# A change to a kernel

A Trainium2 kernel in raw Bass. Each change is traced through the code before it is run; then its result is given, and at the end why.

## The inputs

The reference program's inputs, by name, type and shape:

~~~text
L0_attn_x: float32 [8, 512, 128]
L0_attn_wq: float32 [128, 128]
L0_attn_wk: float32 [128, 128]
L0_attn_wv: float32 [128, 128]
L0_attn_wo: float32 [128, 128]
L0_ffn_Wg: float32 [8, 128]
L0_ffn_W1: float32 [8, 352, 128]
L0_ffn_W2: float32 [8, 128, 352]
L0_ffn_W3: float32 [8, 352, 128]
L1_attn_Wq: float32 [128, 128]
L1_attn_Wk: float32 [128, 128]
L1_attn_Wv: float32 [128, 128]
L1_attn_lambda_params: float32 [4]
L1_attn_g1: float32 [128]
L1_attn_g2: float32 [8]
L1_attn_g3: float32 [128]
L1_attn_W1: float32 [128, 128]
L1_attn_W2: float32 [128, 128]
L1_ffn_router_w: float32 [160, 128]
L1_ffn_expert_bias: float32 [160]
L1_ffn_w_gate: float32 [160, 64, 128]
L1_ffn_w_down: float32 [160, 128, 64]
L1_ffn_w_gate_shared: float32 [64, 128]
L1_ffn_w_down_shared: float32 [128, 64]
~~~

## The kernel

This version passes the check below. Parts that the changes do not touch are left out, as marked.

~~~python
import concourse.bass as bass
from concourse import mybir
from contextlib import ExitStack
import numpy as np
F32 = mybir.dt.float32
BF16 = mybir.dt.bfloat16
I32, U32 = mybir.dt.int32, mybir.dt.uint32
ALU = mybir.AluOpType
ACT = mybir.ActivationFunctionType
AX = mybir.AxisListType
P = 128
D = 128
NB = 8
L = 512
T = L // P
H = 16
HD = D // H
HA = HD + 1
E0, HID0 = 8, 352
U0 = E0 * HID0 // P
E1, INTER = 160, 64
TOPK1 = 8
LAG = 2
RH = 3
TILES = E1 + NB * L * TOPK1 // P
Q = 4
GROUPS = 2 * -(-TILES // (2 * Q * NB))
NG = GROUPS * NB
NJ = NG * Q
# ... lines 30 to 35 left out
PER_BATCH = dict(
# ... lines 37 to 41 left out
    lg1a_ready=1, lg1b_ready=1, probs_ready=1, chosen_ready=1, rank_ps=1, ranka_read=1, rankb_read=1, run_ready=1,
    places_ready=1, idx_ready=1,
    g_ps=U0, up_ps=U0, b_ps=U0, silu_ready=U0, hu_ready=U0, hw_ready=U0, down_done=U0 - 1, acc_done=1,
# ... lines 45 to 60 stand in the diff
        self.readers = {}
    def value(self, name, count):
        if self.reg is None:
            return count
        return (self.reg - self.first) * self.sems[name][1] + count
    def next(self, name, by=1):
        self.count[name] += by
        for names in self.readers.values():
            if name in names:
                names.remove(name)
        return self.sems[name][0], self.value(name, self.count[name])
    def lag(self, name, by):
        c = self.count[name] + 1 - by
        return None if c <= 0 and self.reg is None else (self.sems[name][0], self.value(name, c))
    def bank(self, bank):
        return [self.next(n) for n in list(self.readers.pop(bank, []))]
    def loop(self, reg, first):
        self.reg, self.first, self.entry = reg, first, dict(self.count)
    def loop_end(self, trips):
        for n, (_, per) in self.sems.items():
            got = self.count[n] - self.entry[n]
            assert got in (0, per), f"{n}: {got} events in the loop's body, {per} declared"
            self.count[n] += got * (trips - 1)
        self.reg = None
# ... lines 85 to 90 left out
    for at, name in ((0, "qkv0"), (1, "rope"), (3, "qk_T"), (4, "qkT_copy"), (6, "scores_a"), (7, "mask_a"),
                     (9, "scores_b"), (10, "mask_b"), (11, "av"), (12, "o_norm"), (14, "o_T"), (14, "oT_copy")):
        STEPS.setdefault(31 + 13 * t + at, []).append((name, t))
RES = {"res_silu", "res_gate", "res_T", "res_add", "res_norm", "res_r1", "xn1_T", "xn1T_copy", "router1", "probs1",
       "topk1a", "topk1b", "rank", "place_a", "place_b", "place_c", "scatter"}
STEPS1 = {0: [("a1_T", T - 1), "a1T_copy"], 1: ["ffh1", "gelu1", "xg"], 2: ["ffo1", "s1"], 3: ["shared_up"],
          4: ["shared_down"]}
for t in range(T):
    if t:
        STEPS1.setdefault(3 * t + 1, []).append(("mix1c", t - 1))
        STEPS1.setdefault(3 * t + 2, []).append(("a1_T", t - 1))
    for at, name in ((1, "qkv1"), (1, "elu1"), (2, "mix1a"), (3, "mix1b")):
# ... lines 103 to 112 stand in the diff
    with ctx:
        def sb(name, shape, dt=F32):
            return ctx.enter_context(nc.sbuf_tensor(name, shape, dt))
        def dram(name, shape, dt=F32):
            return nc.dram_tensor(name, shape, dt, kind="Internal").ap()
        w1_0, w3_0 = sb("w1_0", [P, U0 * P]), sb("w3_0", [P, U0 * P])
        w2_0 = sb("w2_0", [P, U0, D])
        wg_1 = sb("wg_1", [P, E1 * INTER])
# ... lines 121 to 126 left out
        before, onesb = sb("before", [P, P], BF16), sb("onesb", [P, P], BF16)
# ... lines 128 to 131 left out
        neg_half, pause, ppause = sb("neg_half", [P, H]), sb("pause", [P, 1]), sb("ppause", [P, 1])
        xs, xn0, xn0Tn, xn0T = sb("xs", [P, T, D]), sb("xn0", [P, T, D]), sb("xn0Tn", [P, L]), sb("xn0T", [P, L])
# ... lines 134 to 139 left out
        qkT, qm, att = sb("qkT", [P, 2 * P]), sb("qm", [P, 4, P]), sb("att", [P, 4, 4 * P])
# ... lines 141 to 143 left out
        sT0n, sT0, gT, pT = sb("sT0n", [P, L]), sb("sT0", [P, L]), sb("gT", [P, L]), sb("pT", [P, L])
        hs, hw = sb("hs", [P, 2, L]), sb("hw", [P, RH, L])
        xr, x1n, xn1, xn1Tn = sb("xr", [P, T, D]), sb("x1n", [P, T, D]), sb("xn1", [P, T, D]), sb("xn1Tn", [P, L])
        ms1, r1, r1all, s8, s8all = sb("ms1", [P, T]), sb("r1", [P, T]), sb("r1all", [P, NB, T]), sb("s8", [P, T]), sb("s8all", [P, NB, T])
        pp = sb("pp", [P, 2, T, E1])
        place, pr = pp[:, 0, :, :], pp[:, 1, :, :]
        m8, p8 = sb("m8", [P, T, 8]), sb("p8", [P, T, 8])
        idxy = sb("idxy", [P, NB + 1, T * 8], U32)
        idx = sb("idx", [P, T * 8], U32)
        pr2 = attf[:, 0:T * E1].rearrange("p (t e) -> p t e", t=T)
        chosen = attf[:, T * E1:T * E1 * 3 // 2].bitcast(BF16).rearrange("p (t e) -> p t e", t=T)
        run, runn = sb("run", [P, E1]), sb("runn", [P, E1])
        pages, pagesn, new = sb("pages", [P, E1]), sb("pagesn", [P, E1]), sb("new", [P, E1])
        pagesi, ones1 = sb("pagesi", [P, E1], I32), sb("ones1", [P, E1])
        given = sb("given", [P, E1])
        shift, shiftn, dshift = sb("shift", [P, E1]), sb("shiftn", [P, E1]), sb("dshift", [P, E1])
# ... lines 160 to 167 stand in the diff
        mn1, mxq1, ex1, qk1, v1, qc1 = rA, rB, rr, qk, sb("v1", [P, D]), sb("qc1", [P, D])
        prodA = attf[:, 0:HD * D].rearrange("p (e d h) -> p e d h", e=HD, d=HD)
# ... lines 170 to 183 stand in the diff
        x1_d, s1_d, sh_d = dram("x1_d", (NB, P, T, D)), dram("s1_d", (NB, P, T, D)), dram("sh_d", (NB, P, T, D))
        xn1T_d, pp_d = dram("xn1T_d", (NB, P, L)), dram("pp_d", (NB, P, 2, T, E1))
        ps = {n: ctx.enter_context(nc.psum_tensor(n, [P, 512], F32)) for n in ("G0", "G1", "B", "V", "ACC", "U", "X0", "X1")}
        G, B, V = [ps["G0"], ps["G1"]], ps["B"], ps["V"]
        ACC, U, X0, X1 = ps["ACC"], ps["U"], ps["X0"], ps["X1"]
        sems = {n: (ctx.enter_context(nc.semaphore(n)), LINKS.get(n, per)) for n, per in PER_BATCH.items()}
        sem = {n: s for n, (s, _) in sems.items()}
        loaded = {n: ctx.enter_context(nc.semaphore(f"{n}_loaded")) for n in ("small", "f0", "w1", "zeros", "tab")}
        once = {n: ctx.enter_context(nc.semaphore(n)) for n in ("const_ready", "zero_ready", "coef_in", "coef_exp", "half_in", "half_ps",
# ... lines 193 to 198 left out
        out_v = out.rearrange("(b t p) d -> b p t d", b=NB, p=P)
        block = ctx.enter_context(nc.Block())
        def layer0(seen, fori, f0):
            f0(-1, False, {"pre"})
            f0(0, True, {"pre"})
            f0(1, True, {"res", "pre"})
            f0(2, True, {"res", "pre"})
            with fori(3, NB - 1) as g:
                seen.loop(g, 3)
                f0(g, True, {"res", "pre"})
# ... lines 209 to 222 stand in the diff
        def settled(eng, seen, name, by=1):
            if seen.count[name]:
                eng.wait_ge(sem[name], seen.value(name, seen.count[name]))
            seen.next(name, by)
        @block.sync
        def _(sp):
            seen = Seen(sems)
            def load(dst, src, name):
                sp.dma_start(dst, src).then_inc(sem[name], 16)
            load(xs[:], x_v[0], "x_loaded")
            load(xr[:], x_v[0], "xr_loaded")
            for t, n in small:
                sp.dma_start(t[:], a[n]).then_inc(loaded["small"], 16)
            for t, n in ((w1_0, "w1_0"), (w3_0, "w3_0"), (w2_0, "w2_0")):
                sp.dma_start(t[:], a[n]).then_inc(loaded["f0"], 16)
            sp.wait_ge(once["zero_ready"], 1)
            sp.dma_start(rows.rearrange("(p j r) d -> p j (r d)", p=P, r=T), x1n[:].rearrange("p t d -> p (t d)").unsqueeze(1).broadcast_to([P, NJ // T, L]))\
                .then_inc(loaded["zeros"], 16)
            for t, n in ((wg_1, "wg_1"), (wd_1, "wd_1"), (wgs, "wgs"), (wds, "wds")):
                sp.dma_start(t[:], a[n]).then_inc(loaded["w1"], 16)
            def f0(b, units, want, more_x=True):
                if "res" in want:
                    sp.wait_ge(*seen.next("x1_ready"))
                    load(x1_d[b - 1], x1n[:], "x1_stored")
                    if not (isinstance(b, int) and b >= NB):
                        load(xr[:], x_v[b], "xr_loaded")
                if "pre" in want:
                    sp.wait_ge(*seen.next("xn0_ready"))
                    if more_x:
                        load(xs[:], x_v[b + 2], "x_loaded")
                if "res" in want:
                    sp.wait_ge(*seen.next("xn1T_ready"))
                    load(xn1T_d[b - 1], xn1Tn[:], "xn1T_stored")
                    sp.wait_ge(*seen.next("places_ready"))
# ... lines 257 to 261 left out
            with sp.Fori(3, NB - 2) as g:
                seen.loop(g, 3)
                f0(g, True, {"res", "pre"})
                seen.loop_end(NB - 5)
            f0(NB - 2, True, {"res", "pre"}, more_x=False)
            f0(NB - 1, True, {"res"})
            f0(NB, False, {"res"})
# ... lines 269 to 276 stand in the diff
            sp.wait_ge(sem["xn1T_stored"], 16 * NB)
            sp.wait_ge(sem["pp_stored"], 16 * NB)
            rows_v = rows.rearrange("(g q p) d -> g p q d", q=Q, p=P)
            def load_rows(n, par):
                done(sp, "xt_ps", n - 2)
                load(xg[:, par, :, :], rows_v[n], f"rows{par}_loaded")
            y_v = y_d.rearrange("(g q p) d -> g p q d", q=Q, p=P)
            def store_y(n, par):
# ... lines 285 to 291 stand in the diff
                        settled(sp, seen, "xg_ready")
                        settled(sp, seen, "sg_ps")
                        load(xin[:], xn1T_d[b], "xin_loaded")
                    load_rows(n, u % 2)
                    if not (isinstance(b, int) and n < LAGY):
                        store_y(n - LAGY, (u - LAGY) % 2)
# ... lines 298 to 322 stand in the diff
            def reuse(bank):
                for s, v in seen.bank(bank):
                    pe.wait_ge(s, v)
            def transposes(bank, src, name):
                for t in range(T):
                    last = nc.tensor.transpose(ps[bank][:, t * P:(t + 1) * P], src(t), ident[:])
                last.then_inc(sem[name], 1)
# ... lines 330 to 334 left out
            def s_router0(t):
                pe.wait_ge(*seen.next("xn0T_ready"))
                reuse("X1")
                for t in range(T):
                    last = nc.tensor.matmul(X1[:, t * E0:(t + 1) * E0], xn0Tn[:, t * P:(t + 1) * P], wr0[:], start=True, stop=True)
                last.then_inc(sem["lg0_ps"], 1)
                seen.readers["X1"] = ["e0_in"]
            def s_cw0_T(t):
# ... lines 343 to 345 left out
                for t in range(T):
                    last = nc.tensor.transpose(xb[0:3 * E0, t * P:(t + 1) * P],
                                               cwp0[:, t, :, :].rearrange("p a e -> p (a e)"), identb[:])
                last.then_inc(sem["cw0T_ps"], 1)
# ... lines 350 to 384 left out
            def s_av(t):
# ... lines 386 to 390 left out
                for h in range(H):
                    last = nc.tensor.matmul(V[:, h * HA:(h + 1) * HA], att[:, h // 4, (h % 4) * P:(h % 4 + 1) * P], vaug[:, h, :],
# ... lines 393 to 415 left out
            def s_router1(t):
# ... lines 417 to 419 left out
                for t in range(T):
                    bank = (X0, V)[t // 2]
                    last = nc.tensor.matmul(bank[:, (t % 2) * E1:(t % 2 + 1) * E1], xn1Tn[:, t * P:(t + 1) * P], wr1[:],
# ... lines 423 to 425 left out
            def s_rank(t):
# ... lines 427 to 434 left out
                for t in range(T):
                    last = nc.tensor.matmul(V[:, 0:E1], onesb[:], chosen[:, t, :], start=(t == 0), stop=(t == T - 1))
# ... lines 437 to 455 left out
            def s_shared_down(t):
                pe.wait_ge(*seen.next("sg_ready"))
                reuse("X1")
                for t in range(T):
                    last = nc.tensor.matmul(X1[:, t * P:(t + 1) * P], sg[0:INTER, t * P:(t + 1) * P], wds[:], start=True, stop=True)
# ... lines 461 to 467 left out
            def s_ffo1(t):
                pe.wait_ge(*seen.next("gl_ready"))
                reuse("X0")
                for t in range(T):
                    last = nc.tensor.matmul(X0[:, t * P:(t + 1) * P], gl[:, t * P:(t + 1) * P], wf2[:], start=True, stop=True)
                last.then_inc(sem["o1_ps"], 1)
                seen.readers["X0"] = ["s1_ready"]
            steps = {n[2:]: f for n, f in locals().items() if n.startswith("s_")}
            def others(table, u, want):
                for name, t in beside(table, u, want):
                    if name in steps:
                        steps[name](t)
            def f0(b, units, want):
                if isinstance(b, int) and b == 0:
                    pe.wait_ge(loaded["f0"], 48)
                if units:
                    pe.wait_ge(*seen.next("rot_ready"))
                for s in range(4 * (U0 + LAG)):
                    u, part = divmod(s, 4)
                    if units and u < U0 and part == 0:
# ... lines 488 to 490 left out
                        nc.tensor.matmul(G[u % 2][:, :], w1_0[:, u * P:(u + 1) * P], xn0T[:], start=True, stop=True).then_inc(sem["g_ps"], 1)
                        seen.next("g_ps")
                    if units and u < U0 and part == 1:
# ... lines 494 to 496 left out
                        nc.tensor.matmul(U[:, :], w3_0[:, u * P:(u + 1) * P], xn0T[:], start=True, stop=True).then_inc(sem["up_ps"], 1)
# ... lines 498 to 514 left out
            pe.wait_ge(loaded["small"], 16 * len(small))
            pe.wait_ge(once["const_ready"], 1)
            layer0(seen, pe.Fori, f0)
            pe.wait_ge(once["half_in"], 1)
            for bank in ("X0", "X1", "V"):
                reuse(bank)
            for k in range(JB):
                last = nc.tensor.matmul(X0[:, k * P:(k + 1) * P], parj[:, k:k + 1].broadcast_to([P, P]), ident[:], start=True, stop=True)
# ... lines 523 to 533 stand in the diff
                def has(k):
                    return k in stages and not (isinstance(b, int) and b == 0 and u < k)
                if has(0):
                    pe.wait_ge(sem[f"rows{u % 2}_loaded"], (b * (GROUPS // 2) + u // 2 + 1) * 16)
                    done(pe, "xt_ready", n - 1)
                    for q in range(Q):
                        last = nc.tensor.transpose(G[0][:, q * P:(q + 1) * P], xg[:, u % 2, q, :], ident[:])
                    last.then_inc(sem["xt_ps"], 1)
                if has(1):
                    done(pe, "xt_ready", n - 1)
                    done(pe, "gt_ready", n - 2)
                    at = columns(0, n - 1, (E1 - 1) * INTER)
                    for q in range(Q):
                        last = nc.tensor.matmul(B[:, q * INTER:(q + 1) * INTER], xgTt[:, q * P:(q + 1) * P],
                                                wg_1[:, bass.ds(at[q], INTER)], start=True, stop=True)
                    last.then_inc(sem["gt_ps"], 1)
                if has(2):
                    done(pe, "gt_ready", n - 2)
                    done(pe, "ht_ready", n - 3)
                    for q in range(Q):
                        last = nc.tensor.transpose(V[:, q * P:(q + 1) * P], h1d[:, q, :, :].rearrange("p a i -> p (a i)"), ident[:])
                    last.then_inc(sem["ht_ps"], 1)
                if has(3):
                    done(pe, "ht_ready", n - 3)
                    done(pe, "y_ready", n - 4)
                    at = columns(1, n - 3, (E1 // 2 - 1) * D)
                    for q in range(Q):
# ... lines 561 to 575 stand in the diff
            def copy(dst, src, after, name):
                if after:
                    act.wait_ge(*seen.next(after))
                nc.scalar.activation(dst, src, ACT.Copy).then_inc(sem[name], 1)
            def s_xn0T_copy(t):
                settled(act, seen, "rot_ready")
# ... lines 582 to 598 left out
            def s_res_silu(t):
                act.wait_ge(*seen.next("acc_done"))
                nc.scalar.activation(gT[:], ACC[:, :], ACT.Silu).then_inc(sem["gT0_ready"], 1)
# ... lines 602 to 604 left out
            def s_probs1(t):
                act.wait_ge(*seen.next("lg1a_ready"))
                act.wait_ge(*seen.next("lg1b_ready"))
                nc.scalar.activation(pr, place, ACT.Sigmoid).then_inc(sem["probs_ready"], 1)
# ... lines 609 to 613 left out
            def s_shared_up(t):
                act.wait_ge(*seen.next("sg_ps"))
                nc.scalar.activation(sg[0:INTER, :], U[0:INTER, :], ACT.Silu).then_inc(sem["sg_ready"], 1)
            def s_shared_down(t):
                act.wait_ge(*seen.next("sh_ps"))
                settled(act, seen, "sh_stored", 16)
                nc.scalar.activation(shb[:], X1[:, :].rearrange("p (t d) -> p t d", t=T), ACT.Copy).then_inc(sem["sh_ready"], 1)
# ... lines 621 to 626 stand in the diff
            steps = {n[2:]: f for n, f in locals().items() if n.startswith("s_")}
            def others(table, u, want):
                for name, t in beside(table, u, want):
                    if name in steps:
                        steps[name](t)
            def f0(b, units, want):
                for s in range(4 * U0):
                    u, part = divmod(s, 4)
                    if units and part == (1 if s > 4 else 1):
# ... lines 636 to 638 left out
                        nc.scalar.activation(hs[:, u % 2, :], G[u % 2][:, :], ACT.Silu).then_inc(sem["silu_ready"], 1)
# ... lines 640 to 642 left out
            act.wait_ge(once["coef_in"], 2)
            nc.scalar.activation(lw[:, 2:4], lw[:, 0:2], ACT.Exp).then_inc(once["coef_exp"], 1)
            layer0(seen, act.Fori, f0)
            def group(n, b, u, stages):
# ... lines 647 to 652 left out
                if has(1):
                    done(act, "gt_ps", n - 1)
                    done(act, "ht_ps", n - 2)
                    nc.scalar.activation(h1d[:], B[:, 0:Q * INTER].rearrange("p (q i) -> p q i", q=Q).unsqueeze(2)
                                         .broadcast_to([P, Q, 2, INTER]), ACT.Silu).then_inc(sem["gt_ready"], 1)
                if has(3):
                    done(act, "y_ps", n - 3)
                    par = (u - 3) % 2 if u < 10 ** 6 else (n - 3) % 2
                    if not (isinstance(b, int) and b == 0 and u < 5):
# ... lines 662 to 681 stand in the diff
            def rsqrt(v, name="rsq"):
                pool.wait_ge(*seen.next(name + "_in"))
                nc.gpsimd.tensor_tensor(v, v, neg_half[:, 0:v.shape[1]], ALU.pow).then_inc(sem[name + "_ready"], 1)
            def waited(name):
                if seen.count[name]:
                    pool.wait_ge(sem[name], seen.value(name, seen.count[name]))
                seen.next(name)
                nc.gpsimd.tensor_tensor(ppause[:], neg_half[:, 0:1], neg_half[:, 0:1], ALU.mult).then_inc(sem[name], 1)
# ... lines 690 to 695 left out
            def s_scatter(t):
                pool.wait_ge(*seen.next("idx_ready"))
                waited("pool_link")
                for t in range(T):
# ... lines 700 to 711 stand in the diff
                            steps[name](t)
            nc.gpsimd.memset(x1n[:], 0.0).then_inc(once["zero_ready"], 1)
            nc.gpsimd.memset(neg_half[:], -0.5).then_inc(once["neg_ready"], 1)
            pool.wait_ge(once["neg_ready"], 1)
            def f0(b, units, want):
                if isinstance(b, int) and b == 1:
                    pool.wait_ge(loaded["zeros"], 16)
# ... lines 719 to 740 stand in the diff
            LK = ["dve_link"]
            def link(ins):
                seen.next(LK[0])
# ... lines 744 to 750 stand in the diff
            def ask(ins, name="rsq"):
                ins.then_inc(sem[name + "_in"], 1)
                seen.next(name + "_in")
# ... lines 754 to 763 left out
            def norm_take(src, dst, name):
                take()
                for t in range(T):
                    last = nc.vector.tensor_scalar(dst[:, t, :], src[:, t, :], mv[:, t, 0:1], rs[:, t:t + 1], ALU.subtract, ALU.mult)
                last.then_inc(sem[name], 1)
# ... lines 769 to 781 left out
            def s_exp0(t):
# ... lines 783 to 786 left out
                nc.vector.tensor_tensor(l0[:], lgt, mx0[:].unsqueeze(2).broadcast_to([P, T, E0]), ALU.subtract).then_inc(sem["e0_in"], 1)
# ... lines 788 to 856 left out
            bres = [0]
# ... lines 858 to 970 left out
            def s_mix1a(t):
                dve.wait_ge(*seen.next("mx1_ready"))
                dve.wait_ge(*seen.next("ex1_ready"))
                nc.vector.scalar_tensor_tensor(qk1[:], ex1[:], -1.0, mxq1[:], ALU.add, ALU.add).then_inc(sem["k1_ready"], 1)
# ... lines 975 to 995 left out
            def s_mix1b(t):
# ... lines 997 to 1001 left out
                link(nc.vector.scalar_tensor_tensor(sq1[:], a1[:], 1.0, a1[:], ALU.mult, ALU.mult, accum_out=rd1[:]))
                join()
                ask(nc.vector.tensor_scalar(rd1[:], rd1[:], 1.0 / D, RMS_EPS, ALU.mult, ALU.add), "rsq1")
            def s_mix1c(t):
                take("rsq1")
                sqf = sq1[:].rearrange("p h d -> p (h d)")
# ... lines 1008 to 1013 stand in the diff
                nc.vector.tensor_tensor(s1b[:], a1b[:], X0[:, :].rearrange("p (t d) -> p t d", t=T), ALU.add).then_inc(sem["s1_ready"], 1)
            steps = {n[2:]: f for n, f in locals().items() if n.startswith("s_")}
            def others(table, u, want):
                for name, t in beside(table, u, want):
                    if name in steps:
                        steps[name](t)
            def f0(b, units, want):
                if isinstance(b, int) and b == 1:
                    dve.wait_ge(loaded["zeros"], 16)
                bres[0] = b - 1
                if units:
                    dve.wait_ge(*seen.next("xn0T_ready"))
                    dve.wait_ge(*seen.next("cw0T_ready"))
                    settled(dve, seen, "acc_done")
                    link(nc.vector.tensor_copy(cw0T[:], cw0Tn[:]))
                    nc.vector.tensor_copy(xn0T[:], xn0Tn[:]).then_inc(sem["rot_ready"], 1)
                for s in range(4 * U0):
                    u, part = divmod(s, 4)
                    if units and part == 2:
# ... lines 1033 to 1039 left out
                        nc.vector.tensor_tensor(hw[:, u % RH, :], hs[:, u % 2, :], B[:, :], ALU.mult).then_inc(sem["hw_ready"], 1)
                    if units and s == 4:
                        dve.wait_ge(*seen.next("sT0_ready"))
                        if "res" in want:
                            dve.wait_ge(sem["pT0_ready"], seen.value("pT0_ready", seen.count["pT0_ready"] + 1))
# ... lines 1045 to 1050 left out
            dve.wait_ge(loaded["small"], 16 * len(small))
# ... lines 1052 to 1055 left out
            nc.vector.memset(vaug[:], 1.0).then_inc(once["const_ready"], 1)
            lm = lam[:].rearrange("p (a b) -> p a b", b=2)
            nc.vector.tensor_tensor(lw[:, 0:2], lm[:, :, 0], lm[:, :, 1], ALU.mult).then_inc(once["coef_in"], 1)
            link(nc.vector.memset(coef[:], SCALE1))
            nc.vector.tensor_scalar(g2r[:], g2r[:], 1.0 - LAMBDA_INIT, None, ALU.mult).then_inc(once["coef_in"], 1)
            dve.wait_ge(once["coef_exp"], 1)
# ... lines 1062 to 1076 left out
            nc.vector.tensor_scalar(tabi[:, 1, :], hj[:], float(D), None, ALU.mult).then_inc(once["tab_ready"], 1)
            nc.vector.scalar_tensor_tensor(parj[:], hj[:], -2.0, ej[:], ALU.mult, ALU.add).then_inc(once["half_in"], 1)
            dve.wait_ge(once["half_ps"], 1)
            nc.vector.tensor_scalar(half_of, X0[:, :], hid[:, 0:1], None, ALU.is_equal).then_inc(once["half_ready"], 1)
            dve.wait_ge(once["half_ready"], 1)
            dve.wait_ge(sem["scattered"], 16 * T * TOPK1 * NB)
            dve.wait_ge(sem["x1_stored"], 16 * NB)
            dve.wait_ge(sem["xn1T_stored"], 16 * NB)
            dve.wait_ge(sem["pp_stored"], 16 * NB)
            nc.vector.memset(pause[:], 0.0).then_inc(once["phase2"], 1)
            LK[0] = "dve_link2"
            def group(n, b, u):
                if isinstance(b, int) and b == 0 and u < 2:
                    return
                done(dve, "ht_ps", n - 2)
                done(dve, "y_ps", n - 3)
# ... lines 1093 to 1143 stand in the diff
    from concourse import mybir as _mybir
    from concourse.bass_utils import run_bass_kernel_spmd as _run
    i = {k: _np.asarray(v) for k, v in inputs.items()}
# ... lines 1147 to 1152 left out
    def rows(v):
# ... lines 1154 to 1168 left out
        "w2_0": tiles(i["L0_ffn_W2"].transpose(0, 2, 1).reshape(-1, D), U0),
# ... lines 1170 to 1205 left out
~~~

## The check

Each version is built for the chip and then run in the instruction-level simulator with its race detector on. The run must end, and the outputs must be finite and agree with the reference within bounds. A version can fail by a data race, a semaphore race, a deadlock, NaN or inf, wrong values, a read of memory that it has not written, or a refusal by the build. The simulator fills memory that was never written with NaN and refuses most reads of bytes that still belong to an earlier tile.

## Change 1, to the kernel above

~~~diff
--- before.py
+++ after.py
@@ -45,16 +45,16 @@
     xg_ready=1, qkv1_ps=T, mn1_ready=T, mx1_ready=T, ex1_ready=T, v1_ready=T, k1_ready=T, prod1_ready=T, a1_ready=T,
     a1T_ps=T, a1T_ready=1, h1_ps=1, gl_ready=1, o1_ps=1, s1_ready=1, sg_ps=1, sg_ready=1, sh_ps=1, sh_ready=1,
     xt_ps=GROUPS, xt_ready=GROUPS, gt_ps=GROUPS, gt_ready=GROUPS, ht_ps=GROUPS, ht_ready=GROUPS, y_ps=GROUPS, y_ready=GROUPS,
-    idxc_ready=1, w8_ready=1, sum_ready=1, g1_ready=1, out_ready=1, gathered_used=T,
+    idxc_ready=1, w8_ready=2 * T, sum_ready=2, g1_ready=2, out_ready=2, gathered_used=2 * T,
     rsq_in=3 + 0, rsq_ready=3 + 0, rsq1_in=2 * T, rsq1_ready=2 * T,
     x_loaded=16, xr_loaded=16, x1_stored=16, xn1T_stored=16, pp_stored=16, scattered=16 * T * TOPK1,
     xin_loaded=16, s1_stored=16, sh_stored=16, rows0_loaded=16 * GROUPS // 2,
     rows1_loaded=16 * GROUPS // 2, y_stored=16 * GROUPS,
-    ppf_loaded=16, x1f_loaded=16, s1f_loaded=16, shf_loaded=16, gath0=16 * TOPK1 * T // 2, gath1=16 * TOPK1 * T // 2,
-    out_stored=16,
-    dve_link=0, dve_link2=0, dve_link3=0, pool_link=1, pool_link3=T,
+    ppf_loaded=16 * 2 * T, x1f_loaded=32, s1f_loaded=32, shf_loaded=32, gath0=16 * TOPK1 * T, gath1=16 * TOPK1 * T,
+    out_stored=32,
+    dve_link=0, dve_link2=0, dve_link3=0, pool_link=1, pool_link3=2 * T,
 )
-LINKS = dict(dve_link=105, dve_link2=41, dve_link3=42)
+LINKS = dict(dve_link=105, dve_link2=41, dve_link3=124)
 class Seen:
     def __init__(self, sems):
         self.sems, self.count, self.reg, self.first = sems, {n: 0 for n in sems}, None, 0
@@ -103,10 +103,31 @@
         STEPS1.setdefault(3 * t + at, []).append((name, t))
 STEPS1[GROUPS - 1] = [("mix1c", T - 1)]
 LATE = {("a1_T", T - 1), ("a1T_copy", 0), ("ffh1", 0), ("gelu1", 0), ("ffo1", 0), ("s1", 0)}
+FIRST_END = NB // 2
+ENDS = {0: [("load_pp", 0), ("load_pp", 1), ("weigh", 7), ("load_s1", 1), ("end_sum", 1)], 1: [("load_pp", 2), ("end_out", 1), "idxc"],
+        2: [("load_pp", 3), ("store_out", 1)], 5: [("load_rest", 0), ("load_s1", 0)], 8: [], 9: [("end_out", 0)],
+        10: [("store_out", 0)], 12: [("load_rest", 1)]}
+for i, (at, used) in enumerate(((2, 4), (3, 5), (5, 7), (6, 8), (8, 10), (9, 11), (11, 13), (12, None))):
+    ENDS.setdefault(at, []).append(("gather", i))
+    if used:
+        ENDS.setdefault(used, []).append(("weigh", i))
+    if i < T:
+        ENDS.setdefault(used + 1, []).append(("load_pp", T + i))
+ENDS[8].append(("end_sum", 0))
+LATE_END = {("weigh", 7), ("load_s1", 1), ("end_sum", 1), ("end_out", 1), ("store_out", 1)}
+ENDING = {"load_pp", "load_rest", "load_s1", "gather", "weigh", "end_sum", "end_out", "store_out", "idxc"}
+for at, names in ENDS.items():
+    STEPS1.setdefault(at, []).extend(names)
+def kind(name, t):
+    if name in RES:
+        return "res"
+    if name in ENDING:
+        return "late_end" if (name, t) in LATE_END else "end"
+    return "late" if (name, t) in LATE else "pre"
 def beside(table, u, want):
     for s in table.get(u, []):
         name, t = s if isinstance(s, tuple) else (s, 0)
-        if ("res" if name in RES else "late" if (name, t) in LATE else "pre") in want:
+        if kind(name, t) in want:
             yield name, t
 def build(nc, a, out):
     ctx = ExitStack()
@@ -160,8 +181,9 @@
         limit, base, scr = sb("limit", [P, E1]), sb("base", [P, E1]), sb("scr", [P, E1])
         cj, ej, hj, parj = sb("cj", [P, JB]), sb("ej", [P, JB]), sb("hj", [P, JB]), sb("parj", [P, JB])
         hji, tabi = sb("hji", [P, JB], I32), sb("tabi", [P, 2, JB], I32)
+        w2f = w2_0[:].rearrange("p u d -> p (u d)")
         half_of = qm[:].rearrange("p a b -> p (a b)")
-        tabs = hw[0:1, 0:2, :].bitcast(I32)
+        tabs = [w2f[0:1, 2048:2560].bitcast(I32), w3_0[0:1, 2048:2560].bitcast(I32)]
         xin, xgT, r1c = sb("xin", [P, L]), xn0, sb("r1c", [P, T])
         xgT = xn0[:].rearrange("p t d -> p (t d)")
         coef, lw = sb("coef", [P, HD]), sb("lw", [P, 4])
@@ -170,14 +192,15 @@
         prodB = attf[:, HD * D:2 * HD * D].rearrange("p (h d e) -> p h d e", h=H, d=HD)
         kv1, at1, sq1, ss1, rd1, a1 = sb("kv1", [P, HD, HD]), sb("at1", [P, H, HD]), sb("sq1", [P, H, HD]), sb("ss1", [P, H]), sb("rd1", [P, 1]), sb("a1", [P, H, HD])
         a1b, a1T, gl, s1b, sg, shb = xn1, oT, sT0, x1n, pT, xr
-        idxc = idx
+        idxc, s8c = sb("idxc", [P, 2, T * 8], U32), sb("s8c", [P, 2, T])
         xg = w1_0[:, 0:2 * Q * D].rearrange("p (r q d) -> p r q d", r=2, q=Q)
         h1d = w1_0[:, 2 * Q * D:3 * Q * D].rearrange("p (q s i) -> p q s i", q=Q, s=2)
         xgTt, hT, ys = xn0T, xn0Tn, hs
-        y8 = att[:].rearrange("p g c -> p (g c)").rearrange("p (r k d) -> p r k d", r=2, k=8)
-        w8, acc, g1, outs = sb("w8", [P, T, 8]), xs, gT, xn1
-        terms = wg_1[:, 0:T * TOPK1 * E1].rearrange("p (k e) -> p k e", e=E1)
-        x1f, s1f, shf = w3_0[:, 0:T * D].rearrange("p (t d) -> p t d", t=T), x1n, xr
+        y8 = w2f[:, 0:2048].rearrange("p (r k d) -> p r k d", r=2, k=8)
+        terms = hw[:].rearrange("p a b -> p (a b)")[:, 0:TOPK1 * E1].rearrange("p (k e) -> p k e", e=E1)
+        w8, g1 = sb("w8", [P, T, 8]), w1_0[:, 2048:2560]
+        acc = w1_0[:, 1536:2048].rearrange("p (t d) -> p t d", t=T)
+        x1f, s1f, shf, outs = (w3_0[:, i * T * D:(i + 1) * T * D].rearrange("p (t d) -> p t d", t=T) for i in range(4))
         rows = dram("rows", (NJ * P, D))
         y_d = dram("y_rows", (NG * Q * P, D))
         tab_d = dram("tile_table", (2, JB * P), I32)
@@ -209,14 +232,19 @@
                 seen.loop_end(NB - 4)
             f0(NB - 1, True, {"res"})
             f0(NB, False, {"res"})
-        def per_batch(seen, fori, f, first=0):
-            f(0)
-            with fori(1, NB) as b:
+        def layer1_passes(seen, fori, f):
+            f(0, {"pre"})
+            with fori(1, FIRST_END) as b:
                 seen.loop(b, 1)
-                f(b)
-                seen.loop_end(NB - 1)
-        def now(b):
-            return {"pre"} if isinstance(b, int) and b == 0 else {"late", "pre"}
+                f(b, {"pre", "late"})
+                seen.loop_end(FIRST_END - 1)
+            f(FIRST_END, {"pre", "late", "end"})
+            with fori(FIRST_END + 1, NB) as b:
+                seen.loop(b, FIRST_END + 1)
+                f(b, {"pre", "late", "end", "late_end"})
+                seen.loop_end(NB - FIRST_END - 1)
+        def ended(b, half):
+            return (b - FIRST_END) * 2 + half
         def done(eng, name, n):
             if not (isinstance(n, int) and n < 0):
                 eng.wait_ge(sem[name], n + 1)
@@ -269,8 +297,9 @@
             sp.wait_ge(once["tab_ready"], 1)
             sp.dma_start(tab_d.rearrange("f (k p) -> p f k", p=P), tabi[:], allow_slow_non_contiguous=True).then_inc(once["tab_out"], 16)
             sp.wait_ge(once["tab_out"], 16)
-            sp.dma_start(tabs, tab_d.rearrange("f (o j) -> o f j", o=1)).then_inc(loaded["tab"], 16)
-            sp.wait_ge(loaded["tab"], 16)
+            for f in range(2):
+                sp.dma_start(tabs[f], tab_d[f:f + 1, :]).then_inc(loaded["tab"], 16)
+            sp.wait_ge(loaded["tab"], 32)
             sp.wait_ge(sem["scattered"], 16 * T * TOPK1 * NB)
             sp.wait_ge(loaded["zeros"], 16)
             sp.wait_ge(sem["x1_stored"], 16 * NB)
@@ -285,7 +314,26 @@
                 done(sp, "y_ready", n)
                 sp.dma_start(y_v[n], ys[:, par, :].rearrange("p (q d) -> p q d", q=Q)).then_inc(once[f"yst{par}"], 16)
             LAGY = 5
-            def layer1(b):
+            def s_load_pp(i, b):
+                if seen.count["ppf_loaded"] >= 16 * T:
+                    sp.wait_ge(*seen.next("w8_ready"))
+                seen.next("ppf_loaded", 16)
+                load(pp[:, :, i % T, :], pp_d[ended(b, i // T)][:, :, i % T, :], "ppf_loaded")
+            def s_load_rest(half, b):
+                load(x1f, x1_d[ended(b, half)], "x1f_loaded")
+                load(shf, sh_d[ended(b, half)], "shf_loaded")
+            def s_load_s1(half, b):
+                sp.wait_ge(sem["s1_stored"], (ended(b, half) + 1) * 16)
+                load(s1f, s1_d[ended(b, half)], "s1f_loaded")
+            def s_store_out(half, b):
+                sp.wait_ge(*seen.next("out_ready"))
+                load(out_v[ended(b, half)], outs, "out_stored")
+            steps = {n[2:]: f for n, f in locals().items() if n.startswith("s_")}
+            def ends(b, u, want):
+                for name, i in beside(STEPS1, u, want):
+                    if name in steps:
+                        steps[name](i, b - 1 if (name, i) in LATE_END else b)
+            def layer1(b, want):
                 for u in range(GROUPS):
                     n = b * GROUPS + u
                     if u == 0:
@@ -298,25 +346,21 @@
                     if u == 6:
                         sp.wait_ge(*seen.next("sh_ready"))
                         load(sh_d[b], shb[:], "sh_stored")
-                    if u == 4 and "late" in now(b):
+                    if u == 4 and "late" in want:
                         sp.wait_ge(*seen.next("s1_ready"))
                         load(s1_d[b - 1], s1b[:], "s1_stored")
-            per_batch(seen, sp.Fori, layer1)
+                    ends(b, u, want)
+            layer1_passes(seen, sp.Fori, layer1)
             for n in range(NG - LAGY, NG):
                 store_y(n, n % 2)
             sp.wait_ge(*seen.next("s1_ready"))
             load(s1_d[NB - 1], s1b[:], "s1_stored")
-            sp.wait_ge(sem["s1_stored"], 16 * NB)
+            for u in range(GROUPS):
+                ends(NB, u, {"late_end"})
+            sp.wait_ge(sem["out_stored"], 16 * NB)
             sp.wait_ge(sem["sh_stored"], 16 * NB)
-            def end(b):
-                load(pp[:], pp_d[b], "ppf_loaded")
-                load(x1f[:], x1_d[b], "x1f_loaded")
-                load(s1f[:], s1_d[b], "s1f_loaded")
-                load(shf[:], sh_d[b], "shf_loaded")
-                sp.wait_ge(*seen.next("out_ready"))
-                load(out_v[b], outs[:], "out_stored")
-            per_batch(seen, sp.Fori, end)
-            sp.wait_ge(sem["out_stored"], 16 * NB)
+            for par in range(2):
+                sp.wait_ge(once[f"yst{par}"], 16 * NG // 2)
         @block.tensor
         def _(pe):
             seen = Seen(sems)
@@ -523,11 +567,11 @@
             last.then_inc(once["half_ps"], 1)
             pe.wait_ge(once["half_ready"], 1)
             pe.wait_ge(loaded["w1"], 64)
-            pe.wait_ge(loaded["tab"], 16)
+            pe.wait_ge(loaded["tab"], 32)
             pe.wait_ge(once["phase2"], 1)
             def columns(field, n, high):
                 _, at = nc.values_load_multi_w_load_instructions(
-                    tabs[0:1, field, bass.ds(n * Q, Q)], engines=[mybir.EngineType.PE], min_val=0, max_val=high,
+                    tabs[field][:, bass.ds(n * Q, Q)], engines=[mybir.EngineType.PE], min_val=0, max_val=high,
                     skip_runtime_bounds_check_because="the table's experts are held below E1")
                 return at
             def group(n, b, u, stages):
@@ -561,15 +605,15 @@
                         last = nc.tensor.matmul(ACC[:, q * P:(q + 1) * P], hT[:, q * P:(q + 1) * P],
                                                 wd_1[:, bass.ds(at[q], D)], start=True, stop=True)
                     last.then_inc(sem["y_ps"], 1)
-            def layer1(b):
+            def layer1(b, want):
                 for u in range(GROUPS):
                     group(b * GROUPS + u, b, u, {0, 1, 2, 3})
-                    others(STEPS1, u, now(b))
-            per_batch(seen, pe.Fori, layer1)
+                    others(STEPS1, u, want)
+            layer1_passes(seen, pe.Fori, layer1)
             for k in range(1, 4):
                 group(NG - 1 + k, NB, 10 ** 6, set(range(k, 4)))
             for u in range(GROUPS):
-                others(STEPS1, u, {"late"})
+                others(STEPS1, u, {"late", "late_end"})
         @block.scalar
         def _(act):
             seen = Seen(sems)
@@ -621,6 +665,9 @@
             def s_a1T_copy(t):
                 act.wait_ge(*seen.next("a1T_ps", T))
                 nc.scalar.activation(a1T[:], X1[:, :], ACT.Copy).then_inc(sem["a1T_ready"], 1)
+            def s_end_sum(half):
+                act.wait_ge(*seen.next("sum_ready"))
+                nc.scalar.activation(g1, acc.rearrange("p t d -> p (t d)"), ACT.Silu).then_inc(sem["g1_ready"], 1)
             def s_gelu1(t):
                 act.wait_ge(*seen.next("h1_ps"))
                 nc.scalar.activation(gl[:], U[:, :], ACT.Gelu).then_inc(sem["gl_ready"], 1)
@@ -662,20 +709,16 @@
                         k = (b * (GROUPS // 2) + (u - 3) // 2) if u < 10 ** 6 else (n - 3) // 2
                         act.wait_ge(once[f"yst{par}"], k * 16)
                     nc.scalar.activation(ys[:, par, :], ACC[:, :], ACT.Copy).then_inc(sem["y_ready"], 1)
-            def layer1(b):
+            def layer1(b, want):
                 for u in range(GROUPS):
                     group(b * GROUPS + u, b, u, {0, 1, 3})
-                    others(STEPS1, u, now(b))
+                    others(STEPS1, u, want)
             act.wait_ge(once["phase2"], 1)
-            per_batch(seen, act.Fori, layer1)
+            layer1_passes(seen, act.Fori, layer1)
             for k in range(1, 4):
                 group(NG - 1 + k, NB, 10 ** 6, {1, 3} if k == 1 else {3})
             for u in range(GROUPS):
-                others(STEPS1, u, {"late"})
-            def end(b):
-                act.wait_ge(*seen.next("sum_ready"))
-                nc.scalar.activation(g1[:], acc[:].rearrange("p t d -> p (t d)"), ACT.Silu).then_inc(sem["g1_ready"], 1)
-            per_batch(seen, act.Fori, end)
+                others(STEPS1, u, {"late", "late_end"})
         @block.gpsimd
         def _(pool):
             seen = Seen(sems)
@@ -700,12 +743,30 @@
                     for k in range(TOPK1):
                         pool.indirect_dma_start(rows, bass.IndirectOffsetOnAxis(ap=idx[:, t * 8 + k:t * 8 + k + 1], axis=0), xn1[:, t, :], None)\
                             .then_inc(sem["scattered"], 16)
+            step_of = [0]
+            def s_gather(i):
+                if i == 0:
+                    pool.wait_ge(*seen.next("idxc_ready"))
+                if i % T == 0:
+                    groups = (E1 + L * TOPK1 // P) // Q + ended(step_of[0], i // T) * (L * TOPK1 // P // Q)
+                    for par in range(2):
+                        pool.wait_ge(once[f"yst{par}"], groups * 8)
+                c = seen.count["gathered_used"] - 1
+                if c > 0 or seen.reg is not None:
+                    pool.wait_ge(sem["gathered_used"], seen.value("gathered_used", c))
+                seen.next("gathered_used")
+                waited("pool_link3")
+                t = i % T
+                for k in range(TOPK1):
+                    pool.indirect_dma_start(y8[:, i % 2, k, :], None, y_d, bass.IndirectOffsetOnAxis(
+                        ap=idxc[:, i // T, t * 8 + k:t * 8 + k + 1], axis=0)).then_inc(sem[f"gath{i % 2}"], 16)
             def s_mix1a(t):
                 rsqrt(ss1[:], "rsq1")
             def s_mix1b(t):
                 rsqrt(rd1[:], "rsq1")
             steps = {n[2:]: f for n, f in locals().items() if n.startswith("s_")}
-            def others(n, table, want):
+            def others(n, table, want, b=0):
+                step_of[0] = b
                 for u in range(n):
                     for name, t in beside(table, u, want):
                         if name in steps:
@@ -719,22 +780,7 @@
                 others(4 * U0, STEPS, want)
             layer0(seen, pool.Fori, f0)
             pool.wait_ge(once["phase2"], 1)
-            per_batch(seen, pool.Fori, lambda b: others(GROUPS, STEPS1, now(b)))
-            for par in range(2):
-                pool.wait_ge(once[f"yst{par}"], 16 * NG // 2)
-            def end(b):
-                for t in range(T):
-                    if t == 0:
-                        pool.wait_ge(*seen.next("idxc_ready"))
-                    c = seen.count["gathered_used"] - 1
-                    if c > 0 or seen.reg is not None:
-                        pool.wait_ge(sem["gathered_used"], seen.value("gathered_used", c))
-                    seen.next("gathered_used")
-                    waited("pool_link3")
-                    for k in range(TOPK1):
-                        pool.indirect_dma_start(y8[:, t % 2, k, :], None, y_d, bass.IndirectOffsetOnAxis(ap=idxc[:, t * 8 + k:t * 8 + k + 1], axis=0))\
-                            .then_inc(sem[f"gath{t % 2}"], 16)
-            per_batch(seen, pool.Fori, end)
+            layer1_passes(seen, pool.Fori, lambda b, want: others(GROUPS, STEPS1, want, b))
         @block.vector
         def _(dve):
             seen = Seen(sems)
@@ -744,7 +790,8 @@
                 ins.then_inc(sem[LK[0]], 1)
                 return ins
             def join():
-                dve.wait_ge(sem[LK[0]], seen.value(LK[0], seen.count[LK[0]]))
+                if seen.count[LK[0]]:
+                    dve.wait_ge(sem[LK[0]], seen.value(LK[0], seen.count[LK[0]]))
             def join_alone():
                 join()
                 nc.vector.memset(pause[:], 0.0)
@@ -1008,6 +1055,40 @@
                 link(nc.vector.tensor_scalar(sqf, g3r[:], rd1[:, 0:1], 1.0, ALU.mult, ALU.add))
                 join()
                 nc.vector.tensor_tensor(a1b[:, t, :], a1[:].rearrange("p h d -> p (h d)"), sqf, ALU.mult).then_inc(sem["a1_ready"], 1)
+            def s_idxc(t):
+                link(nc.vector.tensor_copy(s8c[:], s8all[:, bass.ds(ended(bres[0], 0), 2), :]))
+                nc.vector.tensor_copy(idxc[:], idxy[:, bass.ds(ended(bres[0], 0), 2), :]).then_inc(sem["idxc_ready"], 1)
+            def s_weigh(i):
+                t = i % T
+                dve.wait_ge(*seen.next("ppf_loaded", 16))
+                nc.vector.memset(pause[:], 0.0)
+                link(nc.vector.max(p8[:, t, :], place[:, t, :]))
+                join()
+                for k in range(TOPK1):
+                    link(nc.vector.scalar_tensor_tensor(terms[:, k, :], place[:, t, :], p8[:, t, k:k + 1], pr[:, t, :], ALU.is_equal, ALU.mult,
+                                                        accum_out=w8[:, t, k:k + 1]))
+                join()
+                nc.vector.tensor_scalar(w8[:, t, :], w8[:, t, :], s8c[:, i // T, t:t + 1], None, ALU.mult).then_inc(sem["w8_ready"], 1)
+                dve.wait_ge(*seen.next("w8_ready"))
+                dve.wait_ge(*seen.next(f"gath{i % 2}", 16 * TOPK1))
+                y = y8[:, i % 2, :, :]
+                link(nc.vector.tensor_tensor(y, y, w8[:, t, :].unsqueeze(2).broadcast_to([P, 8, D]), ALU.mult))
+                join()
+                nc.vector.tensor_reduce(acc[:, t, :], y.rearrange("p k d -> p d k"), AX.X, ALU.add).then_inc(sem["gathered_used"], 1)
+            def s_end_sum(half):
+                settled_all("gathered_used")
+                dve.wait_ge(*seen.next("shf_loaded", 16))
+                nc.vector.tensor_tensor(acc, acc, shf, ALU.add).then_inc(sem["sum_ready"], 1)
+            def s_end_out(half):
+                dve.wait_ge(*seen.next("g1_ready"))
+                dve.wait_ge(*seen.next("s1f_loaded", 16))
+                link(nc.vector.tensor_tensor(s1f, s1f, g1.rearrange("p (t d) -> p t d", t=T), ALU.mult))
+                join()
+                dve.wait_ge(*seen.next("x1f_loaded", 16))
+                settled(dve, seen, "out_stored", 16)
+                nc.vector.tensor_tensor(outs, x1f, s1f, ALU.add).then_inc(sem["out_ready"], 1)
+            def settled_all(name):
+                dve.wait_ge(*seen.next(name, T))
             def s_s1(t):
                 dve.wait_ge(*seen.next("o1_ps"))
                 settled(dve, seen, "s1_stored", 16)
@@ -1093,51 +1174,19 @@
                 nc.vector.tensor_tensor(hT[:].rearrange("p (q r) -> p q r", q=Q), V[:, :].rearrange("p (q r) -> p q r", q=Q),
                                         half_of[:, bass.ds((n - 2) * Q, Q)].unsqueeze(2).broadcast_to([P, Q, P]), ALU.mult)\
                     .then_inc(sem["ht_ready"], 1)
-            def layer1(b):
+            def layer1(b, want):
+                if isinstance(b, int) and b == FIRST_END:
+                    join()
+                    LK[0] = "dve_link3"
                 bres[0] = b
                 for u in range(GROUPS):
                     group(b * GROUPS + u, b, u)
-                    others(STEPS1, u, now(b))
-            per_batch(seen, dve.Fori, layer1)
+                    others(STEPS1, u, want)
+            layer1_passes(seen, dve.Fori, layer1)
             for k in range(1, 3):
                 group(NG - 1 + k, NB, 10 ** 6)
             for u in range(GROUPS):
-                others(STEPS1, u, {"late"})
-            LK[0] = "dve_link3"
-            nc.vector.tensor_copy(idxc[:], idxy[:, 0, :]).then_inc(sem["idxc_ready"], 1)
-            def end(b):
-                dve.wait_ge(*seen.next("ppf_loaded", 16))
-                nc.vector.memset(pause[:], 0.0)
-                for t in range(T):
-                    link(nc.vector.max(p8[:, t, :], place[:, t, :]))
-                join()
-                for t in range(T):
-                    for k in range(TOPK1):
-                        link(nc.vector.scalar_tensor_tensor(terms[:, t * TOPK1 + k, :], place[:, t, :], p8[:, t, k:k + 1], pr[:, t, :], ALU.is_equal, ALU.mult,
-                                                            accum_out=w8[:, t, k:k + 1]))
-                join()
-                link(nc.vector.tensor_tensor(w8[:], w8[:], s8all[:, b, :].unsqueeze(2).broadcast_to([P, T, 8]), ALU.mult))
-                join()
-                for t in range(T):
-                    dve.wait_ge(*seen.next(f"gath{t % 2}", 16 * TOPK1))
-                    if t == T - 1:
-                        dve.wait_ge(sem["gath0"], seen.value("gath0", seen.count["gath0"]))
-                        nc.vector.tensor_copy(idxc[:], idxy[:, b + 1, :]).then_inc(sem["idxc_ready"], 1)
-                    y = y8[:, t % 2, :, :]
-                    link(nc.vector.tensor_tensor(y, y, w8[:, t, :].unsqueeze(2).broadcast_to([P, 8, D]), ALU.mult))
-                    join()
-                    nc.vector.tensor_reduce(acc[:, t, :], y.rearrange("p k d -> p d k"), AX.X, ALU.add).then_inc(sem["gathered_used"], 1)
-                    dve.wait_ge(*seen.next("gathered_used"))
-                dve.wait_ge(*seen.next("shf_loaded", 16))
-                nc.vector.tensor_tensor(acc[:], acc[:], shf[:], ALU.add).then_inc(sem["sum_ready"], 1)
-                dve.wait_ge(*seen.next("g1_ready"))
-                dve.wait_ge(*seen.next("s1f_loaded", 16))
-                link(nc.vector.tensor_tensor(s1f[:], s1f[:], g1[:].rearrange("p (t d) -> p t d", t=T), ALU.mult))
-                join()
-                dve.wait_ge(*seen.next("x1f_loaded", 16))
-                settled(dve, seen, "out_stored", 16)
-                nc.vector.tensor_tensor(outs[:], x1f[:], s1f[:], ALU.add).then_inc(sem["out_ready"], 1)
-            per_batch(seen, dve.Fori, end)
+                others(STEPS1, u, {"late", "late_end"})
 def kernel(**inputs):
     import numpy as _np
     import concourse.bacc as _bacc
~~~

### Trace

1. Hunks in order.
- Semaphores per pass grow to two batches: `ppf_loaded=16 * 2 * T`, `w8_ready=2 * T`, `dve_link3=124` and others.
- `ENDS` merges the output stage into `STEPS1`, and `kind` and `LATE_END` select the steps.
- `tabs` moves from `hw` to `w2_0`/`w3_0`. `y8`, `terms`, `g1`, `acc`, `s1f`, `shf` and `outs` move. `idxc` and `s8c` become new tiles.
- `layer1_passes` splits the trips at `FIRST_END`.
- SP: two table loads, then `s_load_pp`, `s_load_rest`, `s_load_s1` and `s_store_out`.
- PE: the table wait becomes 32 and the passes change.
- ACT: `s_end_sum`. Pool: `s_gather`.
- DVE: guarded `join`, `s_idxc`, `s_weigh`, `s_end_sum`, `s_end_out`, and the link switch at b=4.

2. Constants: U0=22, TILES=416, GROUPS=14, NG=112, FIRST_END=4. The `ENDS` lists expand to:
- u=0: load_pp 0, load_pp 1, weigh 7, load_s1 1, end_sum 1
- u=1: load_pp 2, end_out 1, idxc
- u=2: load_pp 3, store_out 1, gather 0
- u=3: gather 1
- u=4: weigh 0
- u=5: load_rest 0, load_s1 0, load_pp 4, weigh 1, gather 2
- u=6: load_pp 5, gather 3
- u=7: weigh 2
- u=8: load_pp 6, weigh 3, gather 4, end_sum 0
- u=9: end_out 0, load_pp 7, gather 5
- u=10: store_out 0, weigh 4
- u=11: weigh 5, gather 6
- u=12: load_rest 1, gather 7
- u=13: weigh 6

Passes b=4..7 take up batches 0,1 / 2,3 / 4,5 / 6,7; the late_end part of batches 1, 3 and 5 runs in the next pass, and the tail runs it for batch 7. All eight are covered.

3. Do the loop counts satisfy `assert got in (0, per)`? In the loop 5..7 one trip has eight weighs (7, then 0..6). DVE links per weigh are 1 max + 8 terms + 1 product = 10, so 80. With idxc 1 and end_out 2 that makes 83, and 83+41=124. `gath0` gets 4·8·16=512, as declared. `ppf_loaded` gets 8·16=128. SP takes `w8_ready` eight times. In trips 1..3 these are all 0. The build assertion holds.

4. Do the aliases overlap?
- `w1_0` (2816 wide): xg 0..1024, h1d 1024..1536, acc 1536..2048, g1 2048..2560.
- `w2f`: y8 0..2048, table 2048..2560.
- `w3_0`: four 512 blocks up to 2048, table 2048..2560.
- `terms` takes 1280 of the 1536 columns of `hw`.

All are disjoint. Both table loads raise `loaded["tab"]`, and both readers wait for the full 32, so that pair closes.

5. Is `y8` protected? Gather 2 at b=4 has count 2, c=1, so it waits for weigh 0. At b=5, gather 0 has c=7, so it waits for weigh 6, the last user of parity 0. Gather 1 waits for the eighth use, weigh 7. `idxc` is rewritten at u=1, after weigh 6 and weigh 7 waited for full `gath0` and `gath1`. `acc` is rewritten by weigh 4 after end_out 0 waited for `g1_ready`. These hold.

6. Can Pool's wait on stored groups deadlock? The threshold is 48 + 8·batch groups. At b=4, u=2, SP has issued stores 0..53, enough for 48. The tight case is b=7, gather 4: it needs 104 groups, so store 103, which SP issues at u=10 (n=108). That store needs `y_ready` 103, from ACT at u=8, before ACT reaches `end_sum`. DVE's group 106 comes before its u=8 steps, and load_pp 7 at u=9 needs only weigh 3. Pool's delayed u=9 reciprocal root holds DVE only from mix1c at u=10, later than what store 103 needs. Progress is possible.

7. Does each wait on `ppf_loaded` identify one load? The writer is `load(pp[:, :, i % T, :], ..., "ppf_loaded")`, guarded by `if seen.count["ppf_loaded"] >= 16 * T`. At b=4 the SP counts are 0, 16, 32 and 48 for i=0..3, so none waits for a use. SP issues four DMAs, two at u=0 and one each at u=1 and u=2, all raising one semaphore. No instruction between them waits for that semaphore. DVE's weigh 0 executes `dve.wait_ge(*seen.next("ppf_loaded", 16))`, a wait for 16 with up to 64 increments issued. The Trainium skill's DMA page says that completion within an issuing engine is not FIFO, and that two in-flight DMAs sharing a semaphore can fill each other's count. So 16 by itself could be, for example, 10 increments from load 0 and 6 from load 1, while part of `pp[:, :, 0, :]` is missing, unless another chain orders those loads before weigh 0.

8. Could another chain order those loads before weigh 0? The waits between them on SP concern `xt_ps` and `y_ready`, and none is on `ppf_loaded` itself. The first consumer of a `pp` load is the very wait in question. The limit through `w8_ready` prevents overwriting a slot: load_pp 4 waits for weigh 0. In the middle, at b=5, load_pp 0 waits for `w8_ready` 5 and load_pp 1 for 6. The same question recurs there. By contrast `rows0`/`rows1` and `gath0`/`gath1` are split by parity, and a further load on each waits for a use. The question stays open as a semaphore race.

9. Is `sh_d` ordered between store and reload? At b=7, u=6, `load(sh_d[b], shb[:], "sh_stored")` writes `sh_d[7]`. At u=12, load_rest 1 reads `sh_d[ended(7, 1)]`, which is `sh_d[7]`. `s_load_rest` has no wait. The `settled(act, seen, "sh_stored", 16)` that would cover batch 7 belongs to a next batch that does not exist, and SP waits for `sh_stored` only at the end. The same queue does not order the two DMAs. No wait on `sh_stored` stands between them in the last pass. For batches up to 5, a later ACT `shared_down` and SP's `sh_ready` wait close it.

10. Is `s1_d` the same? `s_load_s1` waits `(ended + 1) * 16`. For batch 6 the store is at b=7, u=4, and the load at u=5. For batch 7 both are in the tail, store first. DVE's `settled(dve, seen, "s1_stored", 16)` keeps one store in flight, so that wait is unambiguous. `x1f` and `shf` are overwritten only after the preceding `out_ready`, which SP takes in store_out. They close.

11. Does the link switch hold? At b=4 `join()` drains `dve_link2`, then `LK[0] = "dve_link3"`. A join with count zero has nothing of its own outstanding. It closes.

12. Two candidates remain. The shared `ppf_loaded` is met first, at the first weigh of b=4. The `sh_d[7]` reload comes three passes later. The forecast is a semaphore race on `ppf_loaded`, with the DRAM race as the next candidate should the detector accept loads from one queue as ordered on their semaphore.

Verdict before the run: it fails with a semaphore race (chance of passing: 8 in 100).

### Result

The version deadlocked.

~~~text
DeadlockException: Deadlock detected!
simulate(): machine quiescent with 6 timeline(s) still parked — deadlock:
  Core 0: SP waits for DVE, DVE waits for SP.
  The program has branches, so an instruction said to be still to come may never run.
  Core 0: SP is stuck at I-820 (DMACopy, kernel.py:259): s1_ready (Sem168) is 7 and must be >= 8. DVE I-14355 (TensorTensor, kernel.py:1095) would add 1, but comes 4 instructions after I-14348, where DVE is stuck.
  Core 0: DVE is stuck at I-14348 (TensorTensor, kernel.py:1085): s1f_loaded (Sem205) is 112 and must be >= 128. SP I-822 (DMACopy, kernel.py:259) would add 16, but comes 1 instruction after I-820, where SP is stuck.
  Core 0: PL is stuck at I-14370 (EventSemaphore): barrier_Pool_Activation_PE_DVE_SP_gather (Sem96) is 2 and must be >= 4. SP I-14367 (Drain) would add 1, but comes 6 instructions after I-820, where SP is stuck; 1 more instruction would add to it.
  Core 0: ACT is stuck at I-14362 (EventSemaphore, just after kernel.py:673): barrier_Pool_Activation_PE_DVE_SP_release (Sem97) is 0 and must be >= 1. PL I-14371 (EventSemaphore) would add 4, but comes 1 instruction after I-14370, where PL is stuck.
  Core 0: PE is stuck at I-14364 (EventSemaphore, just after kernel.py:516): barrier_Pool_Activation_PE_DVE_SP_release (Sem97) is 0 and must be >= 1. PL I-14371 (EventSemaphore) would add 4, but comes 1 instruction after I-14370, where PL is stuck.
~~~

## Trying a fix

SP is parked at `s1_ready` 7 of 8, DVE at `s1f_loaded` 112 of 128. Layer 1's u=1 list holds ("end_out", 1), u=2 holds `s1`. In passes 5 to 7, end_out 1 closes batch 1, 3 or 5, whose `s1` ran a pass earlier. In the tail it closes batch 7, so DVE wants the eighth `s1_d` reload before running the eighth `s1`. SP issues that reload only after waiting for `s1_ready` 8 and storing. The `ENDS` entry at u=1 closes the cycle. end_out 1 has to follow `s1`; the u=2 extension stands behind it, before `store_out`. Reordering SP cannot help, since the data does not exist. Two places that steps 7 and 9 named get a wait too: the `ppf_loaded` loads, and the reload of `sh_d`.

~~~diff
--- before.py
+++ after.py
@@ -105,6 +105,6 @@
 LATE = {("a1_T", T - 1), ("a1T_copy", 0), ("ffh1", 0), ("gelu1", 0), ("ffo1", 0), ("s1", 0)}
 FIRST_END = NB // 2
-ENDS = {0: [("load_pp", 0), ("load_pp", 1), ("weigh", 7), ("load_s1", 1), ("end_sum", 1)], 1: [("load_pp", 2), ("end_out", 1), "idxc"],
-        2: [("load_pp", 3), ("store_out", 1)], 5: [("load_rest", 0), ("load_s1", 0)], 8: [], 9: [("end_out", 0)],
+ENDS = {0: [("load_pp", 0), ("load_pp", 1), ("weigh", 7), ("load_s1", 1), ("end_sum", 1)], 1: [("load_pp", 2), "idxc"],
+        2: [("load_pp", 3), ("end_out", 1), ("store_out", 1)], 5: [("load_rest", 0), ("load_s1", 0)], 8: [], 9: [("end_out", 0)],
         10: [("store_out", 0)], 12: [("load_rest", 1)]}
 for i, (at, used) in enumerate(((2, 4), (3, 5), (5, 7), (6, 8), (8, 10), (9, 11), (11, 13), (12, None))):
@@ -318,8 +318,9 @@
                 if seen.count["ppf_loaded"] >= 16 * T:
                     sp.wait_ge(*seen.next("w8_ready"))
-                seen.next("ppf_loaded", 16)
+                settled(sp, seen, "ppf_loaded", 16)
                 load(pp[:, :, i % T, :], pp_d[ended(b, i // T)][:, :, i % T, :], "ppf_loaded")
             def s_load_rest(half, b):
                 load(x1f, x1_d[ended(b, half)], "x1f_loaded")
+                sp.wait_ge(sem["sh_stored"], (ended(b, half) + 1) * 16)
                 load(shf, sh_d[ended(b, half)], "shf_loaded")
             def s_load_s1(half, b):
~~~

In the tail DVE now runs `s1` at u=2 and only then end_out 1, so SP can store, reload and store the output. `g1_ready` is still taken before weigh 0 rewrites `acc` at u=4, and link counts per pass stay the same. The new SP waits depend only on DMAs already issued: the preceding `pp` load, and at b=7 the `sh_d[7]` store from u=6. The main risk is a race in `s_gather` or an aliased buffer that the deadlock hid. Chance of passing: 80 in 100.

The patched version passed the check.

The run confirms that the tail ends once end_out 1 follows `s1`; the patched version was not run on a chip. The failing run had reported nothing at the places of the `settled` and `sh_stored` hunks. `settled` gives up the overlap of the `pp` loads; a semaphore per slot would keep it. "ran a pass earlier" is true of batch 5 only: for batches 1 and 3 it was three and two passes.

## Why change 1 failed

The decisive rule comes from the code: each engine issues its tail steps by `u`, and program order together with the semaphore waits must not close a circle. Before the change, DVE ran all of its `{"late"}` tail, `s1` included, before `end` took its first reload, and SP waited for `sem["s1_stored"]` at 16 * NB before loading any `s1f`. The circle needs no timing, so a chip would hang too.

The trace in hindsight. Step 10 stopped short: "For batch 7 both are in the tail, store first." That is true of SP's order, but the step assumed that DVE would reach `s1` before any wait for the load. Step 2's own list held end_out 1 at u=1, and `STEPS1` printed `s1` at u=2. Step 6 looked for deadlock only in Pool's thresholds, and step 12 ranked without the tail.

The forecast race on `ppf_loaded` (steps 7 and 8) was not reported, although the failing run had gone through those waits. The Trainium skill's DMA page still warns that two DMAs in flight can fill one another's count. The failing version was not run on a chip. The `sh_d[7]` store and reload of step 9 were not reported either. Step 9 passed over batch 6: load_rest 0 reads `sh_d[6]` at b=7, u=5, one step before SP takes the `sh_ready` that follows that batch's store; the patch's `sh_stored` wait covers it. The patched version has a wait at both places.

To carry over. When steps of a pipelined pass are drained in a tail, run each engine's tail by hand in issue order: a consumer whose data is a pass or more old in the loop may need, in the tail, a producer that the same engine issues later.
